# A change to a kernel

A Trainium2 kernel in raw Bass. Each change is traced through the code before it is run; then its result is given, and at the end why.

## The reference

~~~python
import numpy as np
import jax
import jax.numpy as jnp
def _softmax(x, axis=-1):
    return jax.nn.softmax(x, axis=axis)
def _gelu(x):
    return jax.nn.gelu(x, approximate=True)
def _silu(x):
    return jax.nn.silu(x)
def _sigmoid(x):
    return jax.nn.sigmoid(x)
def _layernorm(x, axis=-1, eps=1e-05):
    m = jnp.mean(x, axis=axis, keepdims=True)
    v = jnp.var(x, axis=axis, keepdims=True)
    return (x - m) / jnp.sqrt(v + eps)
def _scatter_add(tgt, idx, src, axis=0):
    return tgt.at[idx].add(src)
def _segment_sum(src, seg, n):
    return jax.ops.segment_sum(src, seg, n)
kernel_name = 'mk_macaron_d1_jaxref_r8_c54fbb'
def setup_inputs(seed: int=0):
    np.random.seed(seed)
    _w = jnp.asarray
    def _L0_attn_setup():
        import jax, jax.numpy as jnp
        import numpy as np
        key = jax.random.key(seed)
        ks = jax.random.split(key, 5)
        B, T, D = (4, 512, 128)
        x = jax.random.normal(ks[0], (B, T, D), dtype=jnp.float32)
        Wqkv = jax.random.normal(ks[1], (D, 3 * D), dtype=jnp.float32) * D ** (-0.5)
        bqkv = jax.random.normal(ks[2], (3 * D,), dtype=jnp.float32) * 0.02
        Wout = jax.random.normal(ks[3], (D, D), dtype=jnp.float32) * D ** (-0.5)
        bout = jax.random.normal(ks[4], (D,), dtype=jnp.float32) * 0.02
        return {'x': x, 'Wqkv': Wqkv, 'bqkv': bqkv, 'Wout': Wout, 'bout': bout}
    _L0_attn_in = _L0_attn_setup()
    def _L0_ffn_setup():
        import jax, jax.numpy as jnp
        import numpy as np
        N_EMBD = 128
        NUM_EXPERTS = 8
        TOP_K = 2
        D_FF = 4 * N_EMBD
        B, S = (4, 256)
        key = jax.random.key(seed)
        ks = jax.random.split(key, 7)
        scale = lambda fan_in: 1.0 / np.sqrt(fan_in)
        x = jax.random.normal(ks[0], (B, S, N_EMBD), dtype=jnp.float32)
        W_router = jax.random.normal(ks[1], (N_EMBD, NUM_EXPERTS), dtype=jnp.float32) * scale(N_EMBD)
        b_router = jnp.zeros((NUM_EXPERTS,), dtype=jnp.float32)
        W1 = jax.random.normal(ks[2], (NUM_EXPERTS, N_EMBD, D_FF), dtype=jnp.float32) * scale(N_EMBD)
        b1 = jnp.zeros((NUM_EXPERTS, D_FF), dtype=jnp.float32)
        W2 = jax.random.normal(ks[3], (NUM_EXPERTS, D_FF, N_EMBD), dtype=jnp.float32) * scale(D_FF)
        b2 = jnpp = jnp.zeros((NUM_EXPERTS, N_EMBD), dtype=jnp.float32)
        return {'x': x, 'W_router': W_router, 'b_router': b_router, 'W1': W1, 'b1': b1, 'W2': W2, 'b2': b2}
    _L0_ffn_in = _L0_ffn_setup()
    _d = {'L0_attn_x': _L0_attn_in['x'], 'L0_attn_Wqkv': _L0_attn_in['Wqkv'], 'L0_attn_bqkv': _L0_attn_in['bqkv'], 'L0_attn_Wout': _L0_attn_in['Wout'], 'L0_attn_bout': _L0_attn_in['bout'], 'L0_ffn_W_router': _L0_ffn_in['W_router'], 'L0_ffn_b_router': _L0_ffn_in['b_router'], 'L0_ffn_W1': _L0_ffn_in['W1'], 'L0_ffn_b1': _L0_ffn_in['b1'], 'L0_ffn_W2': _L0_ffn_in['W2'], 'L0_ffn_b2': _L0_ffn_in['b2']}
    _x0 = _d['L0_attn_x']
    _d['L0_attn_x'] = jax.random.normal(jax.random.fold_in(jax.random.key(seed), 1), (4, 512, 128), dtype=_x0.dtype)
    del _x0
    return _d
def reference(L0_attn_x, L0_attn_Wqkv, L0_attn_bqkv, L0_attn_Wout, L0_attn_bout, L0_ffn_W_router, L0_ffn_b_router, L0_ffn_W1, L0_ffn_b1, L0_ffn_W2, L0_ffn_b2):
    def _L0_attn_ref(x, Wqkv, bqkv, Wout, bout):
        import jax, jax.numpy as jnp
        import numpy as np
        qkv = jnp.einsum('btd,de->bte', x, Wqkv) + bqkv
        q, k, v = jnp.split(qkv, 3, axis=-1)
        q = q / jnp.linalg.norm(q, axis=-1, keepdims=True)
        k = k / jnp.linalg.norm(k, axis=-1, keepdims=True)
        kv = jnp.sum(k * v, axis=-2, keepdims=True)
        out = q * kv
        return jnp.einsum('btd,de->bte', out, Wout) + bout
    def _L0_ffn_ref(x, W_router, b_router, W1, b1, W2, b2):
        import jax, jax.numpy as jnp
        import numpy as np
        N_EMBD = 128
        NUM_EXPERTS = 8
        TOP_K = 2
        D_FF = 4 * N_EMBD
        B, S = (4, 256)
        Bv, Sv, D = x.shape
        flat_x = x.reshape(-1, D)
        T = flat_x.shape[0]
        logits = flat_x @ W_router + b_router
        top_vals, top_idx = jax.lax.top_k(logits, TOP_K)
        neg_inf = jnp.full_like(logits, -jnp.inf)
        sparse_logits = neg_inf.at[jnp.arange(T)[:, None], top_idx].set(top_vals)
        router_weights = jax.nn.softmax(sparse_logits, axis=-1)
        final_output = jnp.zeros_like(flat_x)
        for e in range(NUM_EXPERTS):
            expert_mask = jnp.any(top_idx == e, axis=-1)
            h = jax.nn.relu(flat_x @ W1[e] + b1[e])
            y = h @ W2[e] + b2[e]
            w = router_weights[:, e] * expert_mask.astype(x.dtype)
            final_output = final_output + y * w[:, None]
        return final_output.reshape(Bv, Sv, D)
    x = L0_attn_x
    x = x + 0.5 * _L0_ffn_ref(_layernorm(x, axis=-1), L0_ffn_W_router, L0_ffn_b_router, L0_ffn_W1, L0_ffn_b1, L0_ffn_W2, L0_ffn_b2)
    x = x + _L0_attn_ref(_layernorm(x, axis=-1), L0_attn_Wqkv, L0_attn_bqkv, L0_attn_Wout, L0_attn_bout)
    x = x + 0.5 * _L0_ffn_ref(_layernorm(x, axis=-1), L0_ffn_W_router, L0_ffn_b_router, L0_ffn_W1, L0_ffn_b1, L0_ffn_W2, L0_ffn_b2)
    return x
_drawn_inputs = setup_inputs
def setup_inputs(seed=0):
    import zlib
    import numpy as np
    out = dict(_drawn_inputs(seed))
    spreads = {'L0_ffn_b_router': (0.0, 0.1), 'L0_ffn_b1': (0.0, 0.1), 'L0_ffn_b2': (0.0, 0.1)}
    factors = {'L0_attn_bqkv': 2.812}
    for name, (base, spread) in spreads.items():
        noise = np.random.default_rng([zlib.crc32(name.encode()), seed]).standard_normal(out[name].shape)
        drawn = base * np.exp(spread * noise) if base else spread * noise
        out[name] = jnp.asarray(drawn.astype(out[name].dtype))
    for name, factor in factors.items():
        out[name] = (out[name] * factor).astype(out[name].dtype)
    return out
~~~

## The kernel

This version passes the check below. Parts that the changes do not touch are left out, as marked.

~~~python
import itertools
from contextlib import ExitStack
import concourse.bass as bass
from concourse import mybir
P = 128
F32 = mybir.dt.float32
F16 = mybir.dt.float16
I32 = mybir.dt.int32
U32 = mybir.dt.uint32
ALU = mybir.AluOpType
ACT = mybir.ActivationFunctionType
AX_X = mybir.AxisListType.X
EPS = 1e-5
W1_SCALE = 16.0
HALVED = 0.5 / W1_SCALE
FAR = -3.0e38
UNITS = [(layer, (b,)) for layer in range(2) for b in range(4)]
def macaron(nc, x, w_qkv, b_qkv, w_out, b_out, w_router, b_router, w1, b1, w2, b2, out):
    BATCH, SEQ, D = x.shape
    E, _, FF = w1.shape
    CH = FF // P
    TB = SEQ // P
    NT = BATCH * TB
    LAYERS = 2
    GROUP = TB * D
    AHEAD = 2
    PACK = 4
    HALF = E // 2
    assert D == P
    U = len(UNITS)
    more = [(2 * SEQ * len(bs) - E) // P for _, bs in UNITS]
    tiles = [E + m for m in more]
    first = [sum(tiles[:u]) for u in range(U + 1)]
    MAXM = max(more)
    MAXT = max(tiles)
    KMAX = max(len(bs) for _, bs in UNITS) * TB
    unit_of = {(l, b): u for u, (l, bs) in enumerate(UNITS) for b in bs}
    units_in = [sum(l == k for l, _ in UNITS) for k in range(LAYERS)]
    ROUTE_CLOSE = dict(stats=0, turn=0, var=1, xT=1, root=2, scale=2, logits=2, norm=3, copy=4, hi=5, lo=6)
    ROUTE_WIDE = dict(stats=0, turn=1, var=1, root=1, xT=2, scale=3, norm=3, logits=4, copy=5, hi=5, lo=7)
    PICK_CLOSE = dict(choose=0, count=1, place=2, slots=3, scatter=4, names=6)
    PICK_WIDE = dict(choose=0, count=3, place=4, slots=5, names=7, scatter=6)
    ATT = dict(first=0, second=2, stats=4, var=5, norm=7, bias=9, turn=11, xT=12, kv=14, v=15, query=14, q=15, qq=16,
               kk=16, kxv=18, inverse=20, sums=23, weight=24, project=26, out=27)
    KV_APART = 3
    CLOSE = 2
    ROUTE_LEN, PICK_LEN, ATT_LEN = 6, 6, 29
    ARRIVE = 22
    route0 = {0: 0, 1: 11, 2: 20, 3: 45}
    pick = {0: 5, 1: 16, 2: 26, 3: 51}
    fold_at = {(0, 0): 4, (0, 1): 7, (0, 2): 7, (0, 3): 7, (1, 0): 8, (1, 1): 10, (1, 2): 11, (1, 3): 12}
    up_hi_at = {(0, 0): 6, (0, 1): 7, (0, 2): 7, (0, 3): 8, (1, 0): 9, (1, 1): 11, (1, 2): 12, (1, 3): 13}
    up_lo_at = {(0, 0): 9, (0, 1): 9, (0, 2): 9, (0, 3): 9, (1, 0): 10, (1, 1): 12, (1, 2): 13, (1, 3): 14}
    begin = {0: 10}
    sort_at = {j: begin[0] + 2 * j - (3 if j else 2) for j in range(E)}
    LOAD0 = 19
    for u in range(1, U):
        begin[u] = begin[u - 1] + 2 * tiles[u - 1]
    GAP = 20
# ... lines 60 to 66 left out
        pick[u] = route1[UNITS[u][1][-1]] + ROUTE_LEN
# ... lines 68 to 71 left out
    def close(i, a, b):
        return a if i < CLOSE else b
# ... lines 74 to 84 left out
    LATE = 27
# ... lines 86 to 91 left out
    TICKS = max(final.values()) + 8
# ... lines 93 to 95 left out
    def due(n, starts, k):
        return [i for i, t in starts.items() if n - t == k]
    def route_due(n, step, late=0):
        return ([(0, b) for b in range(BATCH) if n == route0[b] + close(b, ROUTE_CLOSE, ROUTE_WIDE)[step] + late]
                + [(1, b) for b in range(BATCH) if n == route1[b] + ROUTE_WIDE[step] + late])
    def pick_due(n, step):
        return [u for u in range(U) if n == pick[u] + close(u, PICK_CLOSE, PICK_WIDE)[step]]
    def att_due(n, step, late=0):
        return due(n, att, ATT[step] + late)
    x_v = x.rearrange("b (p j) d -> b p j d", j=TB)
    out_v = out.rearrange("b (p j) d -> b p j d", j=TB)
    ROOMS = 2
    room_tiles = [max(tiles[u] for u in range(U) if u % ROOMS == r) for r in range(ROOMS)]
    x_rows = [nc.dram_tensor(f"x_rows{r}", (room_tiles[r] * P, 2 * D), F16, kind="Internal").ap() for r in range(ROOMS)]
    y_rows = [nc.dram_tensor(f"y_rows{u}", (tiles[u] * P, D), F32, kind="Internal").ap() for u in range(U)]
    with ExitStack() as ctx:
        def sb(name, shape, dt=F32):
            return ctx.enter_context(nc.sbuf_tensor(name, shape, dt))
        def sem(name):
            return ctx.enter_context(nc.semaphore(name))
        bank = [ctx.enter_context(nc.psum_tensor(f"bank{i}", [P, 512], F32)) for i in range(8)]
# ... lines 117 to 141 left out
        wqkv = sb("wqkv", [P, 3 * D])
        wqkv_top = sb("wqkv_top", [P, 3 * D])
        wout = sb("wout", [P, D])
        b_o = sb("b_o", [P, D])
# ... lines 146 to 163 left out
        STEPS = E * (KMAX - 1)
        t2 = sb("t2", [P, E, STEPS + 1])
        t3 = sb("t3", [P, MAXM, E - 1])
        t5 = sb("t5", [P, 2, NT, E])
        oh = sb("oh", [P, 2, NT, E])
        mask16 = sb("mask16", [P, NT, E], F16)
        start_t = sb("start_t", [P, E])
        base = sb("base", [P, NT, E])
        over = sb("over", [P, NT, E])
        eid_f = sb("eid_f", [P, MAXM])
        slot_i = sb("slot_i", [P, LAYERS, 2, NT], I32)
        eid = sb("eid", [P, U, MAXM], I32)
        dlt = sb("dlt", [P, LAYERS, NT])
        ex = sb("ex", [P, LAYERS, NT])
        den = sb("den", [P, NT])
        wgt = sb("wgt", [P, LAYERS, 2, NT])
        xT = [sb(f"xT{i}", [P, 2, MAXT * P], F16) for i in range(3)]
        h_s = sb("h_s", [P, 3, FF])
        y_sb = [sb(f"y_sb{i}", [P, MAXT, D]) for i in range(2)]
        pairs = sb("pairs", [P, 8 * GROUP])
        part, kxv, v_sb, res_b = (pairs[:, 2 * k * GROUP:2 * (k + 1) * GROUP].rearrange("p (b t d) -> p b t d", b=2, t=TB)
# ... lines 185 to 204 left out
        qkv_in = sem("qkv_in")
        bq_in = sem("bq_in")
        wo_in = sem("wo_in")
        b2_in = sem("b2_in")
        w1_in = [sem(f"w1_in{g}") for g in range(2)]
        w2_in = [sem(f"w2_in{g}") for g in range(2)]
        b1_in = sem("b1_in")
        b1_hi = sem("b1_hi")
        b1_lo = sem("b1_lo")
        u_pos = sem("u_pos")
        u_pick = sem("u_pick")
        u_sort = sem("u_sort")
        u_in = sem("u_in")
        consts = sem("consts")
        x_blank = [sem(f"x_blank{r}") for r in range(ROOMS)]
        wr_mm = sem("wr_mm")
        wr_ok = sem("wr_ok")
        bias_room = sem("bias_room")
        qkv_less = sem("qkv_less")
        w1_fold = sem("w1_fold")
        w1_hi = sem("w1_hi")
        w1_lo = sem("w1_lo")
        b2_hi = sem("b2_hi")
        b2_ok = sem("b2_ok")
# ... lines 229 to 244 left out
        r_eid = sem("r_eid")
        r_ex = sem("r_ex")
        s_done = [sem(f"s_done{u}") for u in range(U)]
        CHUNK = 5
# ... lines 249 to 278 left out
        def order(l, b):
            return l * BATCH + b
        def cols(l, b):
            return slice(order(l, b) * TB, order(l, b) * TB + TB)
        def span(u):
            bs = UNITS[u][1]
            return slice(bs[0] * TB, (bs[-1] + 1) * TB)
        def chunks(u):
            if u == 0:
                return [(E, E + 2), (E + 2, E + 4), (E + 4, tiles[0])]
            return [(k, min(k + CHUNK, tiles[u])) for k in range(0, tiles[u], CHUNK)]
        def stores(u):
            return (tiles[u] + 1) // 2
# ... lines 292 to 294 left out
        def _(sp):
            def row(ap):
                return ap.rearrange("(a n) -> a n", a=1)
            def load_x(b):
                sp.dma_start(res[:, b * TB:(b + 1) * TB, :], x_v[b]).then_inc(x_in[b], 16)
            def load_b1(part, g):
                r = 32 * part + g * CH
                sp.dma_start(b1_raw[r:r + CH, :].rearrange("c (e n) -> c e n", e=HALF),
                             b1[g * HALF:(g + 1) * HALF].rearrange("e (c n) -> c e n", c=CH)).then_inc(b1_in, 16)
            def load_down(g):
                es = slice(g * HALF, (g + 1) * HALF)
                for c in range(CH):
                    sp.dma_start(w2_s[c][:, :].rearrange("p (e d) -> p e d", e=E)[:, es, :],
                                 w2.rearrange("e (c p) d -> c p e d", p=P)[c][:, es, :]).then_inc(w2_in[g], 16)
            def load_blank(r):
                sp.dma_start(x_rows[r].rearrange("(p j) d -> p j d", p=P),
                             nought[:, :].unsqueeze(1).to_broadcast((P, room_tiles[r], 2 * D))).then_inc(x_blank[r], 16)
            load_x(0)
            sp.wait_ge(bias_room, 1)
            for part in range(2):
                for g in range(2):
                    load_b1(part, g)
            sp.dma_start(b_r[:, :], row(b_router).to_broadcast((P, E))).then_inc(br_in, 16)
            sp.wait_ge(bias_room, 2)
            for half in (0, 32):
                sp.dma_start(b2_raw[half:half + 1, :], b2.rearrange("(a e) d -> a (e d)", a=1)).then_inc(b2_in, 16)
            sp.wait_ge(consts, 6)
            load_blank(0)
            load_x(1)
            load_down(0)
            load_down(1)
            load_blank(1)
            load_x(2)
            load_x(3)
            sp.dma_start(wqkv[:, :], w_qkv).then_inc(qkv_in, 16)
            sp.dma_start(wqkv_top[:, :], w_qkv[0:1, :].to_broadcast((P, 3 * D))).then_inc(qkv_in, 16)
            sp.dma_start(wout[:, :], w_out).then_inc(wo_in, 16)
            sp.dma_start(b_o[:, :], row(b_out).to_broadcast((P, D))).then_inc(wo_in, 16)
            def load_sorted(u):
                sp.wait_ge(s_done[u], 16 * 2 * TB * len(UNITS[u][1]))
                if u >= 3:
                    sp.wait_ge(e_up, first[u - 2])
                for c, (k, m) in enumerate(chunks(u)):
                    sp.dma_start_transpose(xT[u % 3][:, :, k * P:m * P], x_rows[u % ROOMS][k * P:m * P, :]).then_inc(x_ld[u % 3][c], 16)
            def store_rows(u, k, m):
                sp.wait_ge(e_y, first[u] + m)
                sp.dma_start(y_rows[u][k * P:m * P, :].rearrange("(j p) d -> p j d", p=P), y_sb[u % 2][:, k:m, :]).then_inc(y_st[u], 16)
            def store_last(b, t):
                sp.wait_ge(c_done, order(1, b) + 1 + t)
                sp.dma_start(out_v[b][:, t, :], res[:, b * TB + t, :]).then_inc(out_st, 16)
            def store_out(b):
                sp.wait_ge(c_done, order(1, b) + 1)
                sp.dma_start(out_v[b], res[:, b * TB:(b + 1) * TB, :]).then_inc(out_st, 16)
            for n in range(TICKS):
                if n == LOAD0:
                    load_sorted(0)
                for u in due(n, begin, -9):
                    if u:
                        load_sorted(u)
                    if u == 1:
                        sp.wait_ge(qkv_less, 1)
                        sp.dma_start(wqkv[0:1, :], row(b_qkv)).then_inc(bq_in, 16)
                if n in down_at:
                    u, j = down_at[n]
                    if j % 2 or j == tiles[u] - 1:
                        store_rows(u, j - j % 2, j + 1)
                for b in due(n, final, 5):
                    if b < BATCH - 1:
                        store_out(b)
                    else:
                        for t in range(TB):
                            store_last(b, t)
            sp.wait_ge(out_st, 16 * (BATCH - 1 + TB))
        @block.gpsimd
        def _(pool):
            g = nc.gpsimd
            g.memset(ident[:, :], 0.0).then_inc(consts, 1)
            g.memset(no_mean[:, :], -1.0 / P).then_inc(consts, 1)
            pool.wait_ge(consts, 2)
            g.affine_select(out=ident[:, :], in_=ident[:, :], compare_op=ALU.not_equal, fill=1.0, base=0,
                            pattern=[[-1, P]], channel_multiplier=1).then_inc(consts, 1)
# ... lines 376 to 379 left out
            g.memset(ones16[:, :], 1.0).then_inc(consts, 1)
            pool.wait_ge(consts, 7)
            g.tensor_copy(centre[:, :], ident[:, :]).then_inc(consts, 1)
            g.affine_select(out=before16[:, :], in_=ones16[:, :], compare_op=ALU.is_gt, fill=0.0, base=0,
                            pattern=[[1, P]], channel_multiplier=-1).then_inc(consts, 1)
            pool.wait_ge(consts, 9)
            g.memset(centre[0:1, :], -1.0).then_inc(consts, 1)
            pool.wait_ge(consts, 10)
            g.memset(centre[0:1, 0:1], 0.0).then_inc(consts, 1)
            g.memset(top[:, :, :], 0.0).then_inc(consts, 1)
            pool.wait_ge(consts, 12)
            for part in range(2):
                pool.wait_ge(consts, 12 + part)
                g.affine_select(out=top[:, :, 0], in_=top[:, :, 0], compare_op=ALU.not_equal, fill=1.0 / W1_SCALE, base=-32 * part,
                                pattern=[[-1, 2 * CH]], channel_multiplier=1).then_inc(consts, 1)
            g.iota(iota_e[:, :], [[1, E]], base=0, channel_multiplier=0,
                   allow_small_or_imprecise_dtypes=True).then_inc(consts, 1)
            g.iota(limit[:, :, :, :], [[0, E], [0, E], [P, KMAX - 1]], base=P, channel_multiplier=0,
                   allow_small_or_imprecise_dtypes=True).then_inc(consts, 1)
            pool.wait_ge(consts, 16)
            g.affine_select(out=limit[:, :, :, :], in_=limit[:, :, :, :], compare_op=ALU.is_gt, fill=-FAR, base=0,
                            pattern=[[1, E], [-1, E], [0, KMAX - 1]], channel_multiplier=0).then_inc(consts, 1)
# ... lines 402 to 407 left out
            g.iota(iota_tile[:, :, :], [[1, MAXM], [-1, E - 1]], base=E - 2, channel_multiplier=0,
                   allow_small_or_imprecise_dtypes=True).then_inc(consts, 1)
            g.memset(ones[:, :], 1.0).then_inc(consts, 1)
            g.memset(b2_s[:, :], 0.0).then_inc(consts, 1)
            g.memset(pick2[:, :], 0.0).then_inc(consts, 1)
            pool.wait_ge(consts, 24)
            g.memset(pick2[0:1, :], W1_SCALE / 16.0).then_inc(consts, 1)
            pool.wait_ge(consts, 25)
            g.memset(pick2[32:33, :], W1_SCALE / 16.0).then_inc(consts, 1)
            def scatter(u):
                l, bs = UNITS[u]
                pool.wait_ge(r_lo, order(l, bs[-1]) + 1)
                pool.wait_ge(r_slot, u + 1)
                if u < ROOMS:
                    pool.wait_ge(x_blank[u], 16)
                else:
                    for c in range(len(chunks(u - ROOMS))):
                        pool.wait_ge(x_ld[(u - ROOMS) % 3][c], 16 * ((u - ROOMS) // 3 + 1))
                for n, (t, c) in enumerate(itertools.product(range(bs[0] * TB, (bs[-1] + 1) * TB), range(2))):
                    if u and n and n % PACK == 0:
                        pool.wait_ge(s_done[u], 16 * n)
                    g.indirect_dma_start(x_rows[u % ROOMS], bass.IndirectOffsetOnAxis(ap=slot_i[:, l, c, t:t + 1], axis=0),
                                         x_s[:, t, :, :].rearrange("p h d -> p (h d)"), None,
                                         bounds_check=tiles[u] * P - 1, oob_is_err=False).then_inc(s_done[u], 16)
                pool.wait_ge(s_done[u], 16 * 2 * TB * len(bs))
            def gather(u):
                l, bs = UNITS[u]
                pool.wait_ge(y_st[u], 16 * stores(u))
                for b in bs:
                    if l:
                        pool.wait_ge(c_done, order(0, b) + 1)
                    for n, (t, c) in enumerate(itertools.product(range(TB), range(2))):
                        if u < U - 1 and n and n % PACK == 0:
                            pool.wait_ge(c_got[b], 16 * (2 * TB * l + n))
                        g.indirect_dma_start(back[:, b, c, t, :], None, y_rows[u],
                                             bass.IndirectOffsetOnAxis(ap=slot_i[:, l, c, b * TB + t:b * TB + t + 1], axis=0)
                                             ).then_inc(c_last[t] if u == U - 1 else c_got[b], 16)
                    if u < U - 1:
                        pool.wait_ge(c_got[b], 16 * 2 * TB * (l + 1))
            for n in range(TICKS):
                for u in pick_due(n, "scatter"):
# ... lines 449 to 453 left out
        def _(act):
            s = nc.scalar
            def load_up(g):
                es = slice(g * HALF, (g + 1) * HALF)
                s.dma_start(w1_raw[:, es, :], w1[es].rearrange("e d f -> d e f")).then_inc(w1_in[g], 16)
            def b1_high():
                act.wait_ge(b1_in, 64)
                s.activation(b1_s[:, :], b1_raw[:, :], ACT.Copy, scale=W1_SCALE).then_inc(b1_hi, 1)
            def b2_high():
                act.wait_ge(b2_in, 32)
                act.wait_ge(consts, 23)
                s.activation(b2_s[0:33, :], b2_raw[0:33, :], ACT.Copy, scale=16.0).then_inc(b2_hi, 1)
            def sorted_in(j):
                act.wait_ge(u_sort, j + 1)
                s.activation(xT[0][:, :, j * P:(j + 1) * P], ps_b[:, 0:2 * P].rearrange("p (h n) -> p h n", h=2), ACT.Copy).then_inc(u_in, 1)
            def weight_up_hi(g, c):
                es = slice(g * HALF, (g + 1) * HALF)
                k = g * CH + c
                act.wait_ge(w1_fold, k + 1)
                s.activation(w1_s[0][c][:, :].rearrange("p (e f) -> p e f", e=E)[:, es, :],
                             fold_ps[k][:, :].rearrange("p (e f) -> p e f", e=HALF), ACT.Copy, scale=W1_SCALE).then_inc(w1_hi, 1)
            def route_root(l, b):
                act.wait_ge(r_var, order(l, b) + 1)
                s.activation(root[:, cols(l, b)], sq[:, cols(l, b)], ACT.Sqrt).then_inc(r_dev, 1)
            def route_norm(l, b, t):
                i = order(l, b)
                if t == 0:
                    act.wait_ge(r_s, i + 1)
                    if i >= 2:
                        act.wait_ge(r_lo, i - 1)
                for k in (t, t + 1):
                    r = s.activation(xn[:, i % 2, k, 1:D], res[:, b * TB + k, 1:D], ACT.Identity,
                                     scale=rstd[:, i * TB + k:i * TB + k + 1], bias=shift[:, i * TB + k:i * TB + k + 1])
                if t:
                    r.then_inc(r_xn, 1)
            def route_hi(l, b):
                i = order(l, b)
                act.wait_ge(r_xn, i + 1)
                if i == 0:
                    act.wait_ge(consts, 5)
                if l:
                    act.wait_ge(s_done[unit_of[(0, b)]], 16 * 2 * TB * len(UNITS[unit_of[(0, b)]][1]))
                s.activation(x_s[:, b * TB:(b + 1) * TB, 0, :], xn[:, i % 2, :, :], ACT.Copy).then_inc(r_hi, 1)
            def route_xT(l, b):
                i = order(l, b)
                act.wait_ge(r_T, i + 1)
                if i >= 2:
                    act.wait_ge(r_lg, i - 1)
                s.activation(xrT[:, i % 2, :], ps_a[:, :], ACT.Copy).then_inc(r_xT, 1)
            def shares(l):
                act.wait_ge(r_dlt, sum(units_in[:l + 1]))
                s.activation(ex[:, l, :], dlt[:, l, :], ACT.Exp).then_inc(r_ex, 1)
            def hidden(u, j):
                q = first[u] + j
                act.wait_ge(e_up, q + 1)
                if q >= 3:
                    act.wait_ge(e_down, q - 2)
                s.activation(h_s[:, q % 3, :], up_ps[q % 3][:, :], ACT.Relu).then_inc(e_hi, 1)
# ... lines 512 to 524 left out
            def att_xT(b):
                act.wait_ge(a_T, b + 1)
                if b >= 2:
                    act.wait_ge(a_q, b - 1)
                s.activation(a_xT[:, b % 2, :], ps_a[:, :], ACT.Copy).then_inc(a_xTc, 1)
            def att_v(b, h):
                act.wait_ge(a_kvm, 2 * b + h + 1)
                if b >= 2:
                    act.wait_ge(a_kxv, 2 * (b - 2) + h + 1)
                s.activation(v_sb[:, b % 2, 2 * h:2 * h + 2, :],
                             (ps_b, ps_c)[h][:, :].rearrange("p (t n) -> p t n", t=2)[:, :, D:2 * D], ACT.Copy)
            def att_kk(b, h):
                for t in (2 * h, 2 * h + 1):
                    r = s.activation(k_sq[:, t, :], (ps_b, ps_c)[h][:, (t % 2) * 2 * D:(t % 2) * 2 * D + D], ACT.Square,
                                     scale=a_xn[:, b % 2, t, 0:1], accum_out=a_sq[:, 1, b * TB + t:b * TB + t + 1])
                r.then_inc(a_kk, 1)
                if h:
                    act.wait_ge(a_kk, 2 * b + 2)
                    s.activation(a_root[:, 0, b * TB:(b + 1) * TB], a_sq[:, 1, b * TB:(b + 1) * TB], ACT.Sqrt).then_inc(a_rk, 1)
            def att_q(b):
                act.wait_ge(a_q, b + 1)
                if b >= 2:
                    act.wait_ge(a_y, b - 1)
                s.activation(q32[:, b % 2, :], ps_a[:, :], ACT.Copy).then_inc(a_qe, 1)
            def att_qq(b):
                s.activation(q_sq[:, b % 2, :], ps_a[:, :], ACT.Square).then_inc(a_qe, 1)
            def att_weight(b):
                act.wait_ge(a_sum, b + 1)
                s.activation(a_sums[:, b, :], ps_b[:, 0:TB + 1], ACT.Copy).then_inc(a_got, 1)
                act.wait_ge(a_got, b + 1)
                if b >= 2:
                    act.wait_ge(a_y, b - 1)
                s.activation(wout_b[:, b % 2, :], wout[:, :], ACT.Copy, scale=a_sums[:, b, TB:TB + 1]).then_inc(a_w, 1)
                s.activation(a_root[:, 1, b * TB:(b + 1) * TB], a_sums[:, b, 0:TB], ACT.Sqrt).then_inc(a_rq, 1)
# ... lines 559 to 603 left out
        def _(dve):
            v = nc.vector
            count = [0]
            def link(ins):
                count[0] += 1
                ins.then_inc(chain, 1)
                dve.wait_ge(chain, count[0])
            def fold_router():
                dve.wait_ge(wr_mm, 1)
                v.tensor_copy(wr_c[:, :], ps_b[:, 0:E]).then_inc(wr_ok, 1)
            def fold_qkv():
                dve.wait_ge(qkv_in, 32)
                v.tensor_tensor(wqkv[:, :], wqkv[:, :], wqkv_top[:, :], ALU.subtract).then_inc(qkv_less, 1)
            def b1_low():
                dve.wait_ge(b1_hi, 1)
                v.scalar_tensor_tensor(out=b1_s[32:64, :], in0=b1_raw[32:64, :], scalar=W1_SCALE, in1=b1_s[32:64, :],
                                       op0=ALU.mult, op1=ALU.subtract).then_inc(b1_lo, 1)
            def b2_low():
                dve.wait_ge(b2_hi, 1)
                v.scalar_tensor_tensor(out=b2_s[32:33, :], in0=b2_raw[32:33, :], scalar=16.0, in1=b2_s[32:33, :],
                                       op0=ALU.mult, op1=ALU.subtract).then_inc(b2_ok, 1)
            def sort_places():
                pre = ps_c[:, 64:64 + TB * E].rearrange("p (t e) -> p t e", e=E)
                v.scalar_tensor_tensor(out=local[:, :, :], in0=pre, scalar=1.0, in1=mask16[:, 0:TB, :], op0=ALU.add, op1=ALU.mult).then_inc(u_pos, 1)
            def sort_rows(j):
                dve.wait_ge(u_pos, 1)
                if j >= 2:
                    dve.wait_ge(u_sort, j - 1)
                v.tensor_tensor(sort_s[:, j % 2, :, :], iota1[:, :].unsqueeze(1).to_broadcast((P, TB, P)),
                                local[:, :, j:j + 1].to_broadcast((P, TB, P)), ALU.is_equal).then_inc(u_pick, 1)
            def weight_up_lo(g, c):
                es = slice(g * HALF, (g + 1) * HALF)
                k = g * CH + c
                dve.wait_ge(w1_hi, k + 1)
                hi, lo = (w1_s[h][c][:, :].rearrange("p (e f) -> p e f", e=E)[:, es, :] for h in range(2))
                v.scalar_tensor_tensor(out=lo, in0=fold_ps[k][:, :].rearrange("p (e f) -> p e f", e=HALF), scalar=W1_SCALE, in1=hi,
                                       op0=ALU.mult, op1=ALU.subtract).then_inc(w1_lo, 1)
            def route_stats(l, b):
                if l == 0:
                    dve.wait_ge(x_in[b], 16)
                i = order(l, b)
                for t in range(TB):
                    r = v.bn_stats(stats[:, i * TB + t, :], res[:, b * TB + t, :])
                link(r)
            def route_var(l, b):
                i = order(l, b)
                for t in range(TB):
                    r = v.bn_aggr(mv[:, i * TB + t, :], stats[:, i * TB + t, :])
                link(r)
                v.tensor_scalar(sq[:, cols(l, b)], mv[:, cols(l, b), 1], EPS, None, ALU.add).then_inc(r_var, 1)
            def route_scale(l, b):
                c = cols(l, b)
                dve.wait_ge(r_dev, order(l, b) + 1)
                link(v.reciprocal(rstd[:, c], root[:, c]))
                v.scalar_tensor_tensor(out=shift[:, c], in0=mv[:, c, 0], scalar=-1.0, in1=rstd[:, c],
                                       op0=ALU.mult, op1=ALU.mult).then_inc(r_s, 1)
            def route_lo(l, b):
                i = order(l, b)
                tt = slice(b * TB, (b + 1) * TB)
                if i == 0:
                    dve.wait_ge(consts, 5)
                dve.wait_ge(r_hi, i + 1)
                v.tensor_tensor(x_s[:, tt, 1, :], xn[:, i % 2, :, :], x_s[:, tt, 0, :], ALU.subtract).then_inc(r_lo, 1)
            def route_logits(l, b):
                dve.wait_ge(r_lg, order(l, b) + 1)
                if l == 0 and b == 0:
                    dve.wait_ge(br_in, 16)
                tt = slice(b * TB, (b + 1) * TB)
                v.tensor_tensor(lg[:, tt, :], ps_c[:, 0:TB * E].rearrange("p (t e) -> p t e", e=E),
                                rstd[:, cols(l, b)].unsqueeze(2).to_broadcast((P, TB, E)), ALU.mult).then_inc(r_raw, 1)
                dve.wait_ge(r_raw, order(l, b) + 1)
                v.tensor_tensor(lg[:, tt, :], lg[:, tt, :], b_r[:, :].unsqueeze(1).to_broadcast((P, TB, E)), ALU.add).then_inc(r_lgc, 1)
            def choose(u):
                l, bs = UNITS[u]
                tt = span(u)
                N = len(bs) * TB
# ... lines 680 to 688 left out
                link(v.tensor_tensor(oh[:, :, tt, :], iota_e[:, :].unsqueeze(1).unsqueeze(1).to_broadcast((P, 2, N, E)),
                                     rank_e[:, tt, 0:2].rearrange("p t c -> p c t").unsqueeze(3).to_broadcast((P, 2, N, E)), ALU.is_equal))
                v.tensor_tensor(mask16[:, tt, :], oh[:, 0, tt, :], oh[:, 1, tt, :], ALU.add).then_inc(r_mask, 1)
                v.tensor_tensor(dlt[:, l, tt], ranked[:, tt, 1], ranked[:, tt, 0], ALU.subtract).then_inc(r_dlt, 1)
            def place(u):
                l, bs = UNITS[u]
                tt = span(u)
                N = len(bs) * TB
# ... lines 697 to 705 left out
                v.scalar_tensor_tensor(out=base[:, tt, :], in0=over[:, tt, :], scalar=float(P), in1=base[:, tt, :],
                                       op0=ALU.mult, op1=ALU.add).then_inc(r_base, 1)
            def place_slots(u):
                l, bs = UNITS[u]
                tt = span(u)
                N = len(bs) * TB
                dve.wait_ge(r_base, u + 1)
                link(v.tensor_tensor(t5[:, :, tt, :], oh[:, :, tt, :], base[:, tt, :].unsqueeze(1).to_broadcast((P, 2, N, E)), ALU.mult))
                with nc.allow_low_precision(reason="one of the summands is not nought, and it is a small whole number"):
                    v.tensor_reduce(slot_i[:, l, :, tt], t5[:, :, tt, :], AX_X, ALU.add).then_inc(r_slot, 1)
            def place_experts(u):
                n = more[u]
                link(v.tensor_tensor(t3[0:1, 0:n, :], iota_tile[0:1, 0:n, :],
                                     start_t[0:1, 1:E].unsqueeze(1).to_broadcast((1, n, E - 1)), ALU.is_ge))
                link(v.tensor_reduce(eid_f[0:1, 0:n], t3[0:1, 0:n, :], AX_X, ALU.add))
                v.tensor_scalar(eid[0:1, u, 0:n], eid_f[0:1, 0:n], float(P), None, ALU.mult).then_inc(r_eid, 1)
            def weights(l):
                dve.wait_ge(r_ex, l + 1)
                link(v.tensor_scalar(den[:, :], ex[:, l, :], 1.0, None, ALU.add))
                link(v.reciprocal(den[:, :], den[:, :]))
                v.tensor_scalar(wgt[:, l, 0, :], den[:, :], HALVED, None, ALU.mult)
                link(v.scalar_tensor_tensor(out=wgt[:, l, 1, :], in0=den[:, :], scalar=HALVED, in1=ex[:, l, :],
                                            op0=ALU.mult, op1=ALU.mult))
            def expert_out(u, j):
                q = first[u] + j
                dve.wait_ge(e_down, q + 1)
                if j == 0 and u >= 2:
                    dve.wait_ge(y_st[u - 2], 16 * stores(u - 2))
                v.tensor_copy(y_sb[u % 2][:, j, :], down_ps[q % 2][:, 0:D]).then_inc(e_y, 1)
            def combine_first(l, b, h):
                i = order(l, b)
                if h == 0:
                    dve.wait_ge(c_got[b], 16 * 2 * TB * (l + 1))
                for t in (2 * h, 2 * h + 1):
                    k = b * TB + t
                    r = v.scalar_tensor_tensor(out=part[:, i % 2, t, :], in0=back[:, b, 0, t, :], scalar=wgt[:, l, 0, k:k + 1],
                                               in1=res[:, k, :], op0=ALU.mult, op1=ALU.add)
                if h:
                    r.then_inc(c_part, 1)
            def combine_second(l, b, h):
                i = order(l, b)
                if h == 0:
                    dve.wait_ge(c_part, i + 1)
                for t in (2 * h, 2 * h + 1):
                    k = b * TB + t
                    r = v.scalar_tensor_tensor(out=res[:, k, :], in0=back[:, b, 1, t, :], scalar=wgt[:, l, 1, k:k + 1],
                                               in1=part[:, i % 2, t, :], op0=ALU.mult, op1=ALU.add)
                if h:
                    r.then_inc(c_done, 1)
            def combine_last(b, t):
                i = order(1, b)
                k = b * TB + t
                dve.wait_ge(c_last[t], 32)
                v.scalar_tensor_tensor(out=part[:, i % 2, t, :], in0=back[:, b, 0, t, :], scalar=wgt[:, 1, 0, k:k + 1],
                                       in1=res[:, k, :], op0=ALU.mult, op1=ALU.add).then_inc(c_part, 1)
                dve.wait_ge(c_part, i + 1 + t)
                v.scalar_tensor_tensor(out=res[:, k, :], in0=back[:, b, 1, t, :], scalar=wgt[:, 1, 1, k:k + 1],
                                       in1=part[:, i % 2, t, :], op0=ALU.mult, op1=ALU.add).then_inc(c_done, 1)
            def att_stats(b):
                dve.wait_ge(c_done, b + 1)
                for t in range(TB):
                    r = v.bn_stats(a_stats[:, b * TB + t, :], res[:, b * TB + t, :])
                link(r)
            def att_var(b):
                c = slice(b * TB, (b + 1) * TB)
                for t in range(TB):
                    r = v.bn_aggr(a_mv[:, b * TB + t, :], a_stats[:, b * TB + t, :])
                link(r)
                v.tensor_scalar(a_sq[:, 0, c], a_mv[:, c, 1], EPS, None, ALU.add)
                v.tensor_scalar(a_shift[:, c], a_mv[:, c, 0], -1.0, None, ALU.mult).then_inc(a_s, 1)
            def att_bias(b):
                if b == 0:
                    dve.wait_ge(wo_in, 32)
                v.tensor_tensor(res_b[:, b % 2, :, :], res[:, b * TB:(b + 1) * TB, :],
                                b_o[:, :].unsqueeze(1).to_broadcast((P, TB, D)), ALU.add).then_inc(a_rb, 1)
            def att_kxv(b, h):
                dve.wait_ge(a_kk, 2 * b + h + 1)
                if b >= 2:
                    dve.wait_ge(a_sum, b - 1)
                v.tensor_tensor(kxv[:, b % 2, 2 * h:2 * h + 2, :],
                                (ps_b, ps_c)[h][:, :].rearrange("p (t n) -> p t n", t=2)[:, :, 0:D],
                                v_sb[:, b % 2, 2 * h:2 * h + 2, :], ALU.mult).then_inc(a_kxv, 1)
            def att_inverse(b):
                dve.wait_ge(a_rk, b + 1)
                v.reciprocal(a_rstd[:, 0, b * TB:(b + 1) * TB], a_root[:, 0, b * TB:(b + 1) * TB]).then_inc(a_p, 1)
# ... lines 791 to 805 left out
            for n in range(TICKS):
# ... lines 807 to 838 left out
                    weights(0)
                if n == share1 + 1:
                    weights(1)
                for g, c in due(n, up_lo_at, 0):
                    weight_up_lo(g, c)
                for j in due(n, sort_at, 0):
                    sort_rows(j)
                if n == 11:
                    b2_low()
                if n == 20:
                    fold_qkv()
                for l, starts in ((0, att), (1, {b: t for b, t in final.items() if b < BATCH - 1})):
                    for k in range(2):
                        for b in due(n, starts, k):
                            combine_first(l, b, k)
                        for b in due(n, starts, k + 2):
                            combine_second(l, b, k)
                for t in range(TB):
                    if n == final[BATCH - 1] + t:
# ... lines 858 to 870 left out
        def _(pe):
            mm = nc.tensor.matmul
            def bank_is_read(kind, i):
                before, k = in_bank_before[(kind, i)]
                if before == "turn":
                    pe.wait_ge(r_xT, k + 1)
                elif before == "att_turn":
                    pe.wait_ge(a_xTc, k + 1)
                else:
                    pe.wait_ge(a_qe, 2 * k + 2)
# ... lines 881 to 893 left out
            def centre_router():
                pe.wait_ge(wr_in, 16)
                pe.wait_ge(consts, 4)
                mm(ps_b[:, 0:E], no_mean[:, :], wr[:, :], start=True, stop=True).then_inc(wr_mm, 1)
            def route_logits(l, b):
                i = order(l, b)
                if i == 0:
                    pe.wait_ge(wr_ok, 1)
                pe.wait_ge(r_xT, i + 1)
                if i:
                    pe.wait_ge(r_base, i)
                for t in range(TB):
                    r = mm(ps_c[:, t * E:(t + 1) * E], xrT[:, i % 2, t * P:(t + 1) * P], wr_c[:, :], start=True, stop=True)
                r.then_inc(r_lg, 1)
            def count_up(u):
                N = len(UNITS[u][1]) * TB
                pe.wait_ge(r_mask, u + 1)
                if u == 0:
                    pe.wait_ge(consts, 9)
                m = mask16[:, span(u), :].rearrange("p t e -> p (t e)")
                o = ps_c[:, 64:64 + (N + 1) * E]
                mm(o[:, 0:N * E], before16[:, :], m, start=True, stop=False, skip_group_check=True)
                for k in range(1, N + 1):
                    r = mm(o[:, k * E:(N + 1) * E], ones16[:, :], m[:, 0:(N + 1 - k) * E], start=False, stop=(k == N), skip_group_check=True)
                r.then_inc(r_pre, 1)
            def fold_up(g, c):
                k = g * CH + c
                if c == 0:
                    pe.wait_ge(w1_in[g], 16)
                if k == 0:
                    pe.wait_ge(consts, 14)
                    pe.wait_ge(b1_lo, 1)
                if k >= 5:
                    pe.wait_ge(w1_lo, k - 2)
                es = slice(g * HALF, (g + 1) * HALF)
                mm(fold_ps[k][:, :], centre[:, :], w1_raw[:, es, c * P:(c + 1) * P], start=True, stop=False)
                mm(fold_ps[k][:, :], top[:, k, :], b1_s[:, :], start=False, stop=True).then_inc(w1_fold, 1)
            def sort_unit(j):
                if j == 0:
                    pe.wait_ge(r_lo, 1)
                else:
                    pe.wait_ge(u_in, j)
                pe.wait_ge(u_pick, j + 1)
                for h in range(2):
                    for t in range(TB):
                        r = mm(ps_b[:, h * P:(h + 1) * P], x_s[:, t, h, :], sort_s[:, j % 2, t, :], start=(t == 0), stop=(t == TB - 1))
                r.then_inc(u_sort, 1)
            def name_experts(us):
                pe.wait_ge(r_eid, us[-1] + 1)
                assert all(more[u] == MAXM for u in us)
                got = nc.values_load_multi_w_load_instructions(
                    eid[0:1, us[0]:us[-1] + 1, :].rearrange("p u m -> p (u m)"), engines=(mybir.EngineType.PE,), min_val=0, max_val=(E - 1) * P,
                    skip_runtime_bounds_check_because="an expert is a count of at most E - 1 starts, and P times that")[1]
                for k, u in enumerate(us):
                    e_of[u] = got[k * MAXM:(k + 1) * MAXM]
            def expert(u, j):
                return j * P if j < E else e_of[u][j - E]
            def product_up(u, j):
                q = first[u] + j
                if u == 0 and j < E:
                    pe.wait_ge(u_in, j + 1)
                if u == 0 and j in (0, HALF):
                    pe.wait_ge(w1_lo, CH * (j // HALF + 1))
                if q == 2:
                    pe.wait_ge(w1_lo, 6)
                for c, (k, m) in enumerate(chunks(u)):
                    if j == k:
                        pe.wait_ge(x_ld[u % 3][c], 16 * (u // 3 + 1))
                e = expert(u, j)
                x_hi, x_lo = xT[u % 3][:, 0, j * P:(j + 1) * P], xT[u % 3][:, 1, j * P:(j + 1) * P]
                for c in range(CH):
                    o = up_ps[q % 3][:, c * P:(c + 1) * P]
                    hi, lo = (w1_s[h][c][:, bass.ds(e, P)] for h in range(2))
                    mm(o, hi, x_hi, start=True, stop=False)
                    mm(o, hi, x_lo, start=False, stop=False)
                    r = mm(o, lo, x_hi, start=False, stop=True)
                r.then_inc(e_up, 1)
# ... lines 971 to 988 left out
            def att_turn(b):
                pe.wait_ge(a_n, b + 1)
                bank_is_read("att_turn", b)
                for t in range(TB):
                    r = nc.tensor.transpose(ps_a[:, t * P:(t + 1) * P], a_xn[:, b % 2, t, :], ident[:, :])
                r.then_inc(a_T, 1)
# ... lines 995 to 1007 left out
            def att_query(b):
                bank_is_read("att_query", b)
                mm(ps_a[:, :], wqkv[:, 0:D], a_xT[:, b % 2, :], start=True, stop=True).then_inc(a_q, 1)
            def att_sums(b):
                pe.wait_ge(a_qe, 2 * b + 2)
                pe.wait_ge(a_p, b + 1)
                for t in range(TB):
                    mm(ps_b[:, t:t + 1], q_sq[:, b % 2, t * P:(t + 1) * P], ones[:, :], start=True, stop=True)
                for t in range(TB):
                    r = mm(ps_b[:, TB:TB + 1], kxv[:, b % 2, t, :], a_rstd[:, 0, b * TB + t:b * TB + t + 1], start=(t == 0), stop=(t == TB - 1))
                r.then_inc(a_sum, 1)
            def att_project(b):
                pe.wait_ge(a_w, b + 1)
                for t in range(TB):
                    r = mm(ps_c[:, t * D:(t + 1) * D], q32[:, b % 2, t * P:(t + 1) * P], wout_b[:, b % 2, :], start=True, stop=True)
                r.then_inc(a_y, 1)
# ... lines 1024 to 1054 left out
_INS = ['L0_attn_x', 'L0_attn_Wqkv', 'L0_attn_bqkv', 'L0_attn_Wout', 'L0_attn_bout', 'L0_ffn_W_router',
        'L0_ffn_b_router', 'L0_ffn_W1', 'L0_ffn_b1', 'L0_ffn_W2', 'L0_ffn_b2']
def kernel(**inputs):
# ... lines 1058 to 1063 left out
    for name in _INS:
        a = _np.ascontiguousarray(inputs[name])
        arrays[f"in_{name}"] = a
        args.append(nc.dram_tensor(f"in_{name}", a.shape, _mybir.dt.from_np(a.dtype), kind="ExternalInput").ap())
    args.append(nc.dram_tensor("out_0", inputs['L0_attn_x'].shape, _mybir.dt.float32, kind="ExternalOutput").ap())
# ... lines 1069 to 1072 left out
~~~

## The check

Each version is built for the chip and then run in the instruction-level simulator with its race detector on. The run must end, and the outputs must be finite and agree with the reference within bounds. A version can fail by a data race, a semaphore race, a deadlock, NaN or inf, wrong values, a read of memory that it has not written, or a refusal by the build. The simulator fills memory that was never written with NaN and refuses most reads of bytes that still belong to an earlier tile. The race detector takes semaphore waits and drains, with what follows from them, as order. Queue order serves between TensorE's matmuls and transposes, except in the row-tile case below; on another engine it does not order a compute instruction's write after an earlier compute instruction's read, whatever the distance. It also counts as data races, when nothing orders them, two engines on one PSUM bank and 32-partition quadrant, reads included; two matmuls from different row tiles of one tiling mode into one bank and quadrant; and two Pool instructions in which different Q7 cores both read or both write the same 16 partitions, the cores being counted from each operand's start partition. A wait on an engine's compute instruction covers its earlier compute instructions. Most reads of SBUF or PSUM bytes last written under another tensor's name are refused, padding included.

## Change 1, to the kernel above

~~~diff
--- before.py
+++ after.py
@@ -170,9 +170,9 @@
         start_t = sb("start_t", [P, E])
         base = sb("base", [P, NT, E])
         over = sb("over", [P, NT, E])
-        eid_f = sb("eid_f", [P, MAXM])
+        digit = sb("digit", [P, MAXM])
         slot_i = sb("slot_i", [P, LAYERS, 2, NT], I32)
-        eid = sb("eid", [P, U, MAXM], I32)
+        eid = sb("eid", [P, U], I32)
         dlt = sb("dlt", [P, LAYERS, NT])
         ex = sb("ex", [P, LAYERS, NT])
         den = sb("den", [P, NT])
@@ -216,6 +216,7 @@
         u_sort = sem("u_sort")
         u_in = sem("u_in")
         consts = sem("consts")
+        digits = sem("digits")
         x_blank = [sem(f"x_blank{r}") for r in range(ROOMS)]
         wr_mm = sem("wr_mm")
         wr_ok = sem("wr_ok")
@@ -318,12 +319,9 @@
             sp.wait_ge(bias_room, 2)
             for half in (0, 32):
                 sp.dma_start(b2_raw[half:half + 1, :], b2.rearrange("(a e) d -> a (e d)", a=1)).then_inc(b2_in, 16)
-            sp.wait_ge(consts, 6)
-            load_blank(0)
             load_x(1)
             load_down(0)
             load_down(1)
-            load_blank(1)
             load_x(2)
             load_x(3)
             sp.dma_start(wqkv[:, :], w_qkv).then_inc(qkv_in, 16)
@@ -414,13 +412,13 @@
             g.memset(pick2[0:1, :], W1_SCALE / 16.0).then_inc(consts, 1)
             pool.wait_ge(consts, 25)
             g.memset(pick2[32:33, :], W1_SCALE / 16.0).then_inc(consts, 1)
+            for m in range(MAXM):
+                g.memset(digit[0:1, m:m + 1], float(E ** m)).then_inc(digits, 1)
             def scatter(u):
                 l, bs = UNITS[u]
                 pool.wait_ge(r_lo, order(l, bs[-1]) + 1)
                 pool.wait_ge(r_slot, u + 1)
-                if u < ROOMS:
-                    pool.wait_ge(x_blank[u], 16)
-                else:
+                if u >= ROOMS:
                     for c in range(len(chunks(u - ROOMS))):
                         pool.wait_ge(x_ld[(u - ROOMS) % 3][c], 16 * ((u - ROOMS) // 3 + 1))
                 for n, (t, c) in enumerate(itertools.product(range(bs[0] * TB, (bs[-1] + 1) * TB), range(2))):
@@ -715,10 +713,13 @@
                     v.tensor_reduce(slot_i[:, l, :, tt], t5[:, :, tt, :], AX_X, ALU.add).then_inc(r_slot, 1)
             def place_experts(u):
                 n = more[u]
+                if u == 0:
+                    dve.wait_ge(digits, MAXM)
                 link(v.tensor_tensor(t3[0:1, 0:n, :], iota_tile[0:1, 0:n, :],
                                      start_t[0:1, 1:E].unsqueeze(1).to_broadcast((1, n, E - 1)), ALU.is_ge))
-                link(v.tensor_reduce(eid_f[0:1, 0:n], t3[0:1, 0:n, :], AX_X, ALU.add))
-                v.tensor_scalar(eid[0:1, u, 0:n], eid_f[0:1, 0:n], float(P), None, ALU.mult).then_inc(r_eid, 1)
+                link(v.tensor_tensor(t3[0:1, 0:n, :], t3[0:1, 0:n, :], digit[0:1, 0:n].unsqueeze(2).to_broadcast((1, n, E - 1)), ALU.mult))
+                with nc.allow_low_precision(reason="the sum is a whole number below 8 to the 7th"):
+                    v.tensor_reduce(eid[0:1, u:u + 1], t3[0:1, 0:n, :].rearrange("p m e -> p (m e)"), AX_X, ALU.add).then_inc(r_eid, 1)
             def weights(l):
                 dve.wait_ge(r_ex, l + 1)
                 link(v.tensor_scalar(den[:, :], ex[:, l, :], 1.0, None, ALU.add))
@@ -940,12 +941,13 @@
                 r.then_inc(u_sort, 1)
             def name_experts(us):
                 pe.wait_ge(r_eid, us[-1] + 1)
-                assert all(more[u] == MAXM for u in us)
                 got = nc.values_load_multi_w_load_instructions(
-                    eid[0:1, us[0]:us[-1] + 1, :].rearrange("p u m -> p (u m)"), engines=(mybir.EngineType.PE,), min_val=0, max_val=(E - 1) * P,
-                    skip_runtime_bounds_check_because="an expert is a count of at most E - 1 starts, and P times that")[1]
+                    eid[0:1, us[0]:us[-1] + 1], engines=(mybir.EngineType.PE,), min_val=0, max_val=E ** MAXM - 1,
+                    skip_runtime_bounds_check_because="each expert is a count of at most E - 1 starts, in three bits")[1]
                 for k, u in enumerate(us):
-                    e_of[u] = got[k * MAXM:(k + 1) * MAXM]
+                    e_of[u] = [digit_of(got[k], m) for m in range(MAXM)]
+            def digit_of(number, m):
+                return ((number >> (3 * m)) & (E - 1)) * P
             def expert(u, j):
                 return j * P if j < E else e_of[u][j - E]
             def product_up(u, j):
~~~

### Trace

1. The diff, hunk by hunk.
   - SBUF: `eid_f` becomes `digit` [P, MAXM] F32. `eid` shrinks from [P, U, MAXM] to [P, U] I32.
   - A new semaphore `digits`.
   - sync: `sp.wait_ge(consts, 6)`, `load_blank(0)` and `load_blank(1)` go. The helper stays defined but uncalled.
   - gpsimd: MAXM memsets of `digit[0:1, m:m+1]` to `float(E ** m)`, each incrementing `digits`. In `scatter`, the `x_blank[u]` wait for u < ROOMS goes.
   - vector: `place_experts` waits on `digits` at u = 0, multiplies `t3` in place by `digit`, and reduces all of it into `eid[0:1, u:u+1]`.
   - tensor: `name_experts` loads one number per unit, and `digit_of` shifts, masks and multiplies by P.

2. Sizes. SEQ = 512, E = 8, P = 128, one batch per unit. `more` = (2*512 - 8)//128 = 1016//128 = 7 for each of the 8 units, so MAXM = 7, and `tiles` = 15. `digit` has the shape of the old `eid_f`, and `eid` shrinks from 56 to 8 elements per partition, so no space question arises.

3. Who writes `digit`, and is it before the first read? Seven Pool memsets write columns 0..6 on partition 0 with 1, 8, 64, 512, 4096, 32768, 262144. `digits` reaches 7, and `dve.wait_ge(digits, MAXM)` asks for exactly 7 before unit 0 reads `digit[0:1, 0:n]` with n = 7. Every increment is by Pool and the only wait is for the full total, so no other set of increments meets it. Later units follow that wait in the vector queue. The memsets touch distinct columns of one partition, and their neighbour `pick2[32:33, :]` is another tensor. Closed by the `digits` wait.

4. Is the packed number exact? `t3` holds 0 or 1 from `is_ge`, and each of the 7 rows has E - 1 = 7 comparisons. A digit is therefore 0..7 and the largest sum is 7*(1 + 8 + ... + 262144) = 2097151. The Trainium skill's VectorE page states that internal compute is FP32, exact only below 2^24 = 16777216. The sum stays below that, and the int32 output is under `allow_low_precision`. `E ** MAXM - 1` = 2097151 agrees with `max_val`.

5. Is `t3` ordered? The compare, the in-place multiply and the reduce are separated by `link`, which waits on `chain`. The reduce no longer has a `link`; it increments `r_eid`. Could unit 1's compare overwrite `t3` while unit 0's reduce reads it? Unit 0's names come at tick 5 + 6 = 11. Unit 1's `choose` comes at tick 16, and its printed `link(v.tensor_tensor(oh...` waits on a vector instruction issued after that reduce. A wait on an engine's compute instruction covers its earlier compute instructions, so the read has ended before unit 1's names at 22. Later units likewise pass through `choose` before their names. Closed by that `link`.

6. The tensor side. `pe.wait_ge(r_eid, us[-1] + 1)` still counts one increment per unit, now on the reduce itself. The loaded slice `eid[0:1, us[0]:us[-1] + 1]` has len(us) contiguous elements, and `got[k]` matches. `digit_of(number, m)` gives ((n >> 3m) & 7) * 128, at most 896; `bass.ds(e, P)` ends at 1024 = E * P, the width of `w1_s`. Whether the expression builder accepts the shift and mask is not shown; nothing printed refuses them. `product_down`, partly left out, presumably uses `expert` too; no verdict rests on it.

7. The removed waits on sync. `sp.wait_ge(consts, 6)` stood in front of `load_blank(0)`, whose source `nought` is a constant. The loads that follow it, `load_x(1)`, `load_down(0)` and so on, read inputs and write their own buffers. Nothing printed needs `consts` there.

8. The removed wait on `x_blank[u]` in `scatter`. It ordered the blanking write before the scattered rows. With the blanking gone there is no second writer for u < ROOMS, so no race comes from its absence. The remaining question is what the blanking wrote that nobody writes now.

9. Writers of `x_rows[r]`. The only remaining one is `g.indirect_dma_start(x_rows[u % ROOMS], ...)`. For unit 0 the loop is t in 0..3 and c in 0..1: 8 DMAs of 128 rows, so at most 1024 rows written. The room has 15 * 128 = 1920 rows. At least 896 of them are written by nobody before unit 0's read.

10. Readers. `load_sorted(0)` at tick 19 waits for `s_done[0]` at 16*2*4*1 = 128, i.e. all eight scatters. It then issues `sp.dma_start_transpose` for `chunks(0)` = (8, 10), (10, 12), (12, 15): rows 1024..1279, 1280..1535 and 1536..1919. Tiles 0..7 of unit 0 do not pass through here: `sorted_in` writes them into `xT[0]` on chip. So unit 0 reads just the overflow tiles.

11. Could the scatters happen to fill rows 1024..1919? That would need 896 of 1024 assignments to overflow. A slot belongs to tile j < 8 for an expert's first 128 rows, so the overflow is the part of each expert's count above 128. With 1024 assignments over 8 experts, averaging 128 each, the overflow is a modest part. Even in the most skewed case, top-2 choices are distinct, so two experts at 512 each give 2*384 = 768 overflow rows, still under 896. So at least 128 rows are unwritten whatever the routing. This is certain, not data dependent.

12. Does an earlier unit leave data there? Unit 0 is the first user of room 0, so no. Unit 1 is likewise the first in room 1: `load_sorted(1)` reads tiles 0..14, all 1920 rows, of which 1024 are written. From unit 2 the rooms keep some old rows, which does not mend the first two.

13. What follows if such a read were let through? The unwritten F16 rows are NaN. They become columns of `xT[0]`, are the moving operand of `mm(o, hi, x_hi, ...)`, and pass to `h_s` and `y_rows`. The gathers fetch only slots in `slot_i`, so outputs might stay finite. But NaN would be on the way, and the read itself comes first.

14. Weighing. The digit packing holds: `digits` covers `digit`, and the sum is exact. The fault is the missing fill of `x_rows`: on every schedule `load_sorted(0)` reads rows that were never written. The run is expected to stop at that transposing DMA with a read of unwritten memory; NaN on the way is the nearest alternative label.

Verdict before the run: it reads memory that it has not written, or goes out of bounds (chance of passing: 5 in 100).

### Result

The version produced NaN or inf.

~~~text
NonfiniteError: x_rows0 has 62976 nan elements, 96.09375%
~~~

## Trying a fix

Steps 9 to 11 found this: `x_rows0` is never blanked. The message's 62976 elements at 96.09375% imply 65536 examined, the size of rows 1024..1279, chunk (8, 10), leaving 246 rows NaN. Both fills and their waits must return; step 12 names the same slip in `x_rows1`.

~~~diff
--- before.py
+++ after.py
@@ -320,7 +320,10 @@
             for half in (0, 32):
                 sp.dma_start(b2_raw[half:half + 1, :], b2.rearrange("(a e) d -> a (e d)", a=1)).then_inc(b2_in, 16)
+            sp.wait_ge(consts, 6)
+            load_blank(0)
             load_x(1)
             load_down(0)
             load_down(1)
+            load_blank(1)
             load_x(2)
             load_x(3)
@@ -419,5 +422,7 @@
                 pool.wait_ge(r_lo, order(l, bs[-1]) + 1)
                 pool.wait_ge(r_slot, u + 1)
-                if u >= ROOMS:
+                if u < ROOMS:
+                    pool.wait_ge(x_blank[u], 16)
+                else:
                     for c in range(len(chunks(u - ROOMS))):
                         pool.wait_ge(x_ld[(u - ROOMS) % 3][c], 16 * ((u - ROOMS) // 3 + 1))
~~~

Both rooms are filled with zeros once `nought` is ready, and `x_blank[u]` orders each fill before the scatters that overwrite part of it. No new buffer or semaphore is needed, and these waits are those of the passing kernel. The digit packing stays. The stopped run may have hidden a fault in it, chiefly in the shift and mask on the loaded number or in the unlinked reduce, but its exactness and order trace cleanly, so a pass is likely. Chance of passing: 88 in 100.

The patched version passed the check.

The run confirms that filling both rooms before their scatters removes the NaN read, and that the digit packing, kept whole, gives accepted values in the simulator; the patched version was not run on a chip. The patch cures the fault and gives up the part of the change that dropped the fills and their waits. Whether `load_blank(1)` alone is needed was not tested apart, though step 12's count for `x_rows1` says that it is. No other printed place needs mending.

## Why change 1 failed

The rule that decides the case is the check's own: memory that was never written holds NaN, and a DMA that fetches such bytes is reported even where no output depends on them. Before the change `load_blank` wrote every row of each room from `nought`, and `pool.wait_ge(x_blank[u], 16)` kept that fill ahead of the scatters.

On a chip (not run) the rows would hold leftovers. In `mm(o, hi, x_hi, ...)` each token is its own column, and `gather` fetches only slots in `slot_i`, so the outputs would likely be untouched; `product_down`, partly left out, must also keep tokens apart. Likely only the checker objects.

The trace in hindsight. The trace reached the real cause; steps 9 to 11 decided it, and the recount agrees. The run met the read as NaN in the rows fetched, so step 14's two descriptions are one event. The label that the verdict put first, a read of unwritten memory, was still not the one reported; the report was NaN, which step 14 had ranked second. Step 5 took the call of `place_experts` at the names tick from left-out lines, and step 6 guessed that `product_down` uses `expert`. The message of the failing run says nothing of the digit packing or of the shift and mask. The patched version keeps them unchanged, and its pass shows that they build and give accepted values in the simulator.

To carry over. When a change removes a fill of a buffer that is scattered into by index and then read in whole tiles, count the rows the scatters can write against the rows the first reader takes.
